# A change to a kernel

A Trainium2 kernel in raw Bass. Each change is traced through the code before it is run; then its result is given, and at the end why.

## The inputs

From the reference program:

~~~python
kernel_name = 'mk_flamingo_gated_d2_seqx_r4_6a0ac6'
~~~

The reference program's inputs, by name, type and shape:

~~~text
x: float32 [8, 512, 256]
ctx_1024: float32 [8, 512, 256]
mask_Bx1xS2_if1: int32 [8, 1, 512]
g_xattn: float32 [2]
g_ffn: float32 [2]
L0_xattn_wq: float32 [256, 256]
L0_xattn_bq: float32 [256]
L0_xattn_wk: float32 [256, 256]
L0_xattn_bk: float32 [256]
L0_xattn_wv: float32 [256, 256]
L0_xattn_bv: float32 [256]
L0_xattn_wo: float32 [256, 256]
L0_xattn_bo: float32 [256]
L0_ffn_wg: float32 [256, 8]
L0_ffn_fc1_w: float32 [8, 1024, 256]
L0_ffn_fc1_b: float32 [8, 1024]
L0_ffn_fc2_w: float32 [8, 1024, 256]
L0_ffn_fc2_b: float32 [8, 256]
L0_ffn_ln_gamma: float32 [256]
L0_ffn_ln_beta: float32 [256]
L1_xattn_q_map: float32 [256, 256]
L1_xattn_k_map: float32 [256, 256]
L1_xattn_v_map: float32 [256, 256]
L1_xattn_output_map: float32 [256, 256]
L1_ffn_weight: float32 [256, 256]
L1_ffn_bias: float32 [256]
~~~

## The kernel

This version passes the check below. Parts that the changes do not touch are left out, as marked.

~~~python
from contextlib import ExitStack
import concourse.bass as bass
from concourse import mybir
F32 = mybir.dt.float32
BF16 = mybir.dt.bfloat16
F32R = mybir.dt.float32r
I32 = mybir.dt.int32
ACT = mybir.ActivationFunctionType
ALU = mybir.AluOpType
AX = mybir.AxisListType
ds = bass.ds
P = 128
B, SEQ, D = 8, 512, 256
TPB = SEQ // P
NT = B * TPB
N = B * SEQ
KD = D // P
H, DH = 16, 16
G, HG = 4, 4
# ... lines 20 to 26 left out
VW = DH + 1
# ... lines 28 to 37 left out
class Values:
    def __init__(self, S, l):
        self.ctx = ExitStack()
        self.rows = self.ctx.enter_context(S.nc.sbuf_tensor(f"values{l}", [P, NT, H, VW], F32))
    def of(self, b):
        return self.rows[:, b * TPB:(b + 1) * TPB, :, 0:DH]
    def count_column(self, e):
        return e.memset(self.rows[:, :, :, DH:VW], 1.0)
def past(value):
    return not isinstance(value, int) or value > 0
def rounds(e, lag, lead=0):
    def run(body):
        for i in range(B + lag):
# ... lines 51 to 70 left out
def build(nc, a, out, stop=99):
    ctx = ExitStack()
    with ctx:
        S = Shared()
        S.nc, S.a, S.out, S.w = nc, a, out, {}
        S.sem = lambda name: ctx.enter_context(nc.semaphore(name))
        S.stage_sems, S.sems_ctx = [], ExitStack()
        def sb(name, shape, dt=F32):
            return ctx.enter_context(nc.sbuf_tensor(name, shape, dt))
# ... lines 80 to 82 left out
        S.X = sb("X", [P, NT, D])
        S.BIG = sb("BIG", [P, NT, D])
        S.ident = sb("ident", [P, P])
        S.identb = sb("identb", [P, P], BF16)
        S.onesb = sb("onesb", [P, P], BF16)
        S.triu = sb("triu", [P, P], BF16)
        S.rank8 = sb("rank8", [P, E])
        S.half = sb("half", [P, TPB])
        S.tg = sb("tg", [P, 4])
        S.w0 = sb("w0", [P, 4, KD, D])
# ... lines 93 to 101 left out
        S.b1T = sb("b1T", [P, E * KF])
        S.idx = sb("idx", [P, 2, NT])
        S.gate = sb("gate", [P, 2, NT])
        S.logit = sb("logit", [P, NT, E])
        S.slot_get = sb("slot_get", [P, SLOTS], I32)
        S.slot_put = sb("slot_put", [P, SLOTS], I32)
        S.amax = sb("amax", [P, B])
        S.wscale, S.wrscale = sb("wscale", [P, 1]), sb("wrscale", [P, 1])
        S.wquant = sb("wquant", [P, KD, D], BF16)
        S.qs = [dram(f"qs{l}", (H, 2, DH, N)) for l in range(2)]
        S.ks = [dram(f"ks{l}", (H, 2, DH, N)) for l in range(2)]
        S.key_centre = [dram(f"key_centre{l}", (8, N)) for l in range(2)]
        S.query_centre = dram("query_centre", (8, SEQ))
        S.outs = [dram(f"outs{l}", (B * G, HG, 32, SEQ)) for l in range(2)]
        S.normed = dram("normed", (N, D))
        S.ytok = dram("ytok", (E * CAP + 2 * N, D))
# ... lines 118 to 135 left out
    S.stage_sems = []
def setup(S):
    nc, a = S.nc, S.a
    ctx, sb, ps, sem = scope(S, "s")
    with ctx:
# ... lines 141 to 148 left out
        pw = [ps(f"pw{j}", [P, KD, KD, P]) for j in range(4)]
        pb = ps("pb", [P, E * KF])
        pv = ps("pv", [P, D])
        S.ld_c, S.ld_x = [sem(f"ld_c{j}") for j in range(2)], [sem(f"ld_x{j}") for j in range(3)]
        S.ld_m, S.ld_small = [sem(f"ld_m{j}") for j in range(2)], sem("ld_small")
# ... lines 154 to 156 left out
        with nc.Block() as block:
# ... lines 158 to 175 left out
            def _(e):
                e.memset(S.ident[:, :], 0.0).then_inc(id0, 1)
                e.memset(S.onesb[:, :], 1.0).then_inc(id0, 1)
                e.memset(S.half[:, :], -0.5).then_inc(idd, 1)
# ... lines 180 to 201 left out
            def _(e):
                e.wait_ge(ld_g, 32)
                e.activation(S.tg[:, :], gl[:, :], ACT.Tanh).then_inc(ev, 1)
                for j, w in enumerate(("wq0", "wk0", "wv0", "wo0")):
                    if past(4 * j + 4):
                        e.wait_ge(tr, 4 * j + 4)
                    e.activation(S.w[w][:, :, :], pw[j][:, :, :, :], ACT.Copy, scale=0.25 if w == "wq0" else 1.0).then_inc(ev, 1)
                e.wait_ge(tr, 17)
                e.activation(S.b1T[:, :], pb[:, :], ACT.Copy).then_inc(ev, 1)
            @block.vector
            def _(e):
# ... lines 213 to 222 left out
                e.tensor_tensor(mparts[:, 1, :], mf[:, 1, :], mparts[:, 0, :], ALU.subtract).then_inc(c.up(), 1)
# ... lines 224 to 242 left out
def load_tokens(S, e, b0, b1, count):
    e.dma_start(S.X[:, b0 * TPB:b1 * TPB, :], S.a["x"][b0:b1, :, :].rearrange("b (t p) c -> p (b t) c", p=P)).then_inc(count, 16)
class Norm:
    def __init__(self, S, sb, sem, n="", sets=2):
        self.S, self.sets = S, sets
# ... lines 248 to 262 left out
    def power(self, e, b, j):
# ... lines 264 to 268 left out
        e.tensor_tensor(self.rstd[j][:, :], self.var[j][:, :], self.S.half[:, :], ALU.pow).then_inc(self.powed, 1)
    def apply(self, e, b, j, src, dst):
# ... lines 271 to 274 left out
        for t in range(TPB):
            e.tensor_scalar(dst[:, t, :], src[:, t, :], self.mv[j][:, t, 0:1], self.rstd[j][:, t:t + 1],
                            ALU.subtract, ALU.mult).then_inc(self.normed, 1)
# ... lines 278 to 298 left out
class Inputs:
    def __init__(self, S, l):
        self.S, self.l, self.ctx = S, l, ExitStack()
# ... lines 302 to 314 left out
    def clear(self, e):
# ... lines 316 to 325 left out
    def load_half(self, e, b):
        if 2 <= b < 2 + 2 * EARLY_GROUPS:
            n, half = (b - 2) // 2, (b - 2) % 2
            e.wait_ge(self.blank[n], 2)
            load_group(self.S, self.l, e, n, self.q[n], self.k[n], self.ld[n], range(half * (LOADS // 2), (half + 1) * (LOADS // 2)))
def load_group(S, l, e, n, q, k, count, which):
    b, g = n // G, n % G
    at = slice(b * SEQ, (b + 1) * SEQ)
    lo, hi = CENTRE
    moves = [(k[lo:hi, :, :], S.key_centre[l][:, at].rearrange("s (o t) -> s o t", o=1).broadcast_to([hi - lo, 2, SEQ])),
             (q[lo:hi, :, :], S.query_centre[:, :].rearrange("s (o t) -> s o t", o=1).broadcast_to([hi - lo, 2, SEQ]))]
    for hh in range(2):
        r, heads = FIRST_ROW[hh], slice(g * HG + hh, (g + 1) * HG, 2)
        moves += [(k[r:r + 2 * DH, :, :], S.ks[l][heads, 0:2, :, at].rearrange("h s d t -> (s d) h t")),
                  (q[r + DH:r + 3 * DH, :, :], S.qs[l][heads, 0:2, :, at].rearrange("h s d t -> (s d) h t")),
                  (k[r + 2 * DH:r + 3 * DH, :, :], S.ks[l][heads, 0, :, at].rearrange("h d t -> d h t")),
                  (q[r:r + DH, :, :], S.qs[l][heads, 0, :, at].rearrange("h d t -> d h t"))]
# ... lines 343 to 349 left out
class Projection:
    def __init__(self, sem, name, dst, full, parts, stored):
        self.name, self.dst, self.full, self.parts, self.stored = name, dst, full, parts, stored
        self.depth = len(parts)
        self.done, self.taken, self.high, self.low = (sem(f"{x}_{name}") for x in ("done", "taken", "high", "low"))
    def cut_high(self, e, b, evictions):
        e.wait_ge(self.taken, (b + 1) * evictions)
        if b >= self.depth:
            e.wait_ge(self.stored[b % self.depth], 64 * (b // self.depth))
        e.activation(self.parts[b % self.depth][HI], self.full[:, :, :], ACT.Copy).then_inc(self.high, 1)
    def cut_low(self, e, b):
        hi, lo = self.parts[b % self.depth]
        e.wait_ge(self.high, b + 1)
        e.tensor_tensor(lo, self.full[:, :, :], hi, ALU.subtract).then_inc(self.low, 1)
# ... lines 364 to 390 left out
def project(S):
    nc, a = S.nc, S.a
    S.values = values = Values(S, 0)
    S.inputs = inputs = Inputs(S, 0)
    ctx, sb, ps, sem = scope(S, "p")
    with ctx:
# ... lines 397 to 405 left out
        pC, pH = ps("pC", [P, KD, SEQ]), ps("pH", [P, KD, SEQ])
        pJ = [ps(f"pJ{j}", [P, KD, SEQ]) for j in range(2)]
        one, counted = sem("one"), sem("counted")
# ... lines 409 to 422 left out
        with nc.Block() as block:
# ... lines 424 to 454 left out
            def _(e):
# ... lines 456 to 471 left out
                for b in range(B):
# ... lines 473 to 476 left out
                    if b:
                        e.wait_ge(q0.taken, b * KD)
# ... lines 479 to 482 left out
                    e.wait_ge(k0.taken, (b + 1) * KD)
# ... lines 484 to 487 left out
            def _(e):
                nb.power(e, 0, 0)
                values.count_column(e).then_inc(counted, 1)
                inputs.clear(e)
# ... lines 492 to 501 left out
            def _(e):
                e.activation(bq4[:, :], S.w["bq"][:, :], ACT.Copy, scale=0.25).then_inc(one, 1)
                e.wait_ge(one, 1)
                for n, j in enumerate(raw):
                    e.activation(w[j][HI], raw[j][:, :, :], ACT.Copy).then_inc(whi, 1)
                def high_context(b):
# ... lines 508 to 510 left out
                    e.activation(cT[HI][:, :, :], pC[:, :, :], ACT.Copy).then_inc(high_c, 1)
                def high_tokens(b):
# ... lines 513 to 515 left out
                    e.activation(hT[HI][:, :, :], pH[:, :, :], ACT.Copy).then_inc(high_h, 1)
                high_context(0)
                for b in range(B):
# ... lines 519 to 523 left out
                    e.activation(values.of(b), by_head(as_tokens(v0_bank(b))), ACT.Copy).then_inc(v_taken, 1)
# ... lines 525 to 527 left out
                    for t in range(KD):
                        e.activation(q0.full[:, t, :], q0_bank(b)[:, t, :], ACT.Identity, bias=bq4[:, t:t + 1]).then_inc(q0.taken, 1)
                    q0.cut_high(e, b, KD)
            @block.vector
            def _(e):
                def mask(b):
                    e.wait_ge(S.ld_m[b % 2], 16 * (b // 2 + 1))
                    if b:
                        e.wait_ge(k0.taken, b * KD)
                    e.tensor_scalar(mb[:, :], mask_buffer(S, b), 0.0, None, ALU.not_equal).then_inc(mke, 1)
                def stats(b):
                    e.wait_ge(S.ld_x[min(b, 2)], 16)
                    nb.stats(e, b, 0, S.X[:, ds(b * TPB, TPB), :])
                def apply(b):
                    if b:
                        e.wait_ge(turned_h, b)
                    nb.apply(e, b, 0, S.X[:, ds(b * TPB, TPB), :], hn)
                def low_context(b):
                    e.wait_ge(high_c, b + 1)
                    e.tensor_tensor(cT[LO][:, :, :], pC[:, :, :], cT[HI][:, :, :], ALU.subtract).then_inc(low_c, 1)
                def low_tokens(b):
                    e.wait_ge(high_h, b + 1)
                    e.tensor_tensor(hT[LO][:, :, :], pH[:, :, :], hT[HI][:, :, :], ALU.subtract).then_inc(low_h, 1)
                stats(0)
                for n, j in enumerate(raw):
                    e.wait_ge(whi, n + 1)
                    e.tensor_tensor(w[j][LO], raw[j][:, :, :], w[j][HI], ALU.subtract).then_inc(wlo, 1)
                low_context(0)
                apply(0)
                mask(0)
                for b in range(B):
                    low_tokens(b)
                    e.wait_ge(mke, b + 1)
                    e.wait_ge(k0.done, b + 1)
                    if b:
                        e.wait_ge(k0.low, b)
                    for t in range(KD):
                        e.scalar_tensor_tensor(out=k0.full[:, t, :], in0=k0_bank(b)[:, t, :], scalar=S.w["bk"][:, t:t + 1],
                                               in1=mb[:, :], op0=ALU.add, op1=ALU.mult).then_inc(k0.taken, 1)
                    if b + 1 < B:
                        stats(b + 1)
                        mask(b + 1)
                        low_context(b + 1)
                        apply(b + 1)
                q0.cut_low(e, B - 1)
def out_rows(S, b, g):
    r, kd = (g % 2) * HALF, g // 2
    return S.BIG[r:r + HALF, b * TPB + kd * KD:b * TPB + (kd + 1) * KD, :].rearrange("p t d -> p (t d)")
def attended(S, b, k, t):
    return S.BIG[:, b * TPB + k * KD:b * TPB + (k + 1) * KD, :].rearrange("p t d -> p (t d)")[:, t * P:(t + 1) * P]
EARLY_BATCHES = 6
EARLY, LATE = range(2)
class Division:
    ROWS = slice(0, EARLY_BATCHES * H), slice(EARLY_BATCHES * H, B * H)
    def __init__(self, S, l):
        self.S, self.ctx = S, ExitStack()
        sb = lambda name, shape, dt=F32: self.ctx.enter_context(S.nc.sbuf_tensor(f"d{l}_{name}", shape, dt))
        self.den, self.rec = sb("den", [P, SEQ]), sb("rec", [P, SEQ])
        self.parts = [sb(f"parts{j}", [P, SEQ], F32R) for j in range(2)]
        self.pick = sb("pick", [P, P, DH], F32R)
        self.back = [S.sem(f"d{l}_back{j}") for j in range(2)]
        self.inverted, self.high, self.low, self.picked, self.spread, self.scaled = (
            S.sem(f"d{l}_{x}") for x in ("inverted", "high", "low", "picked", "spread", "scaled"))
    def make_pick(self, e):
        e.tensor_copy(self.pick[:, :, :], self.S.ident[:, :].rearrange("p (h o) -> p h o", o=1).broadcast_to([P, P, DH])
                      ).then_inc(self.picked, 1)
    def invert(self, e, part):
        batches = (EARLY_BATCHES, B - EARLY_BATCHES)[part]
        e.wait_ge(self.back[part], 2 * 16 * G * batches)
        e.reciprocal(self.rec[self.ROWS[part], :], self.den[self.ROWS[part], :]).then_inc(self.inverted, 1)
    def cut_high(self, e, part):
        e.wait_ge(self.inverted, part + 1)
        e.activation(self.parts[HI][self.ROWS[part], :], self.rec[self.ROWS[part], :], ACT.Copy).then_inc(self.high, 1)
    def cut_low(self, e, part):
        rows = self.ROWS[part]
        e.wait_ge(self.high, part + 1)
        e.tensor_tensor(self.parts[LO][rows, :], self.rec[rows, :], self.parts[HI][rows, :], ALU.subtract).then_inc(self.low, 1)
    def scale(self, e, src, b, k):
        rows = self.S.BIG[:, b * TPB + k * KD:b * TPB + (k + 1) * KD, :].rearrange("p t d -> p (t d)")
        e.wait_ge(self.spread, b * KD + k + 1)
        e.tensor_tensor(rows, rows, src[:, :], ALU.mult).then_inc(self.scaled, 1)
    def spread_rows(self, e, out, b, k):
        if b == 0 and k == 0:
            e.wait_ge(self.picked, 1)
            e.wait_ge(self.low, 1)
        if b == EARLY_BATCHES and k == 0:
            e.wait_ge(self.low, 2)
        rows = self.ROWS[EARLY] if b < EARLY_BATCHES else slice(0, P)
        heads = P // DH
        row = b * H + k * heads
        pick = self.pick[rows, row:row + heads, :].rearrange("p h o -> p (h o)")
        e.matmul(out[:, :], pick, self.parts[HI][rows, :], start=True, stop=False)
        e.matmul(out[:, :], pick, self.parts[LO][rows, :], start=False, stop=True).then_inc(self.spread, 1)
def attention(S, l):
    nc = S.nc
    S.division = division = Division(S, l)
    ctx, sb, ps, sem = scope(S, f"a{l}")
    U = 2 * TPB
# ... lines 626 to 633 stand in the diff
        k = inputs.k + [sb(f"k{j}", [P, 2, SEQ], F32R) for j in range(EARLY_GROUPS, G)]
        v = S.values.rows
        pexp = [inputs.room[:, 2 * t:2 * t + 2, :].rearrange("p a (k t) -> p (a k) t", k=KD) for t in range(TPB)]
        nmax = [sb(f"nmax{j}", [P, COLS]) for j in range(2)]
# ... lines 638 to 645 stand in the diff
            ldw, wred, wvc = sem("ldw"), sem("wred"), sem("wvc")
            wmax, wmaxg, wmaxc, wrec = (sb(x, [P, 1]) for x in ("wmax", "wmaxg", "wmaxc", "wrec"))
        clear = sem("clear")
        blank = [sem(f"blank{j}") for j in range(EARLY_GROUPS, G)]
        ld_first = inputs.ld + [sem(f"ld_first{j}") for j in range(EARLY_GROUPS, G)]
        ld = [sem(f"ld{j}", keep=True) for j in range(G)]
        mrow = [sem(f"mrow{j}") for j in range(G)]
# ... lines 653 to 662 stand in the diff
            else:
                e.wait_ge(ld[n % G], 16 * LOADS * (n // G))
        with nc.Block() as block:
            @block.sync
            def _(e):
                def subtract_maxima(n):
                    j = n % G
                    e.wait_ge(nturned, n + 1)
                    if n >= G:
                        e.wait_ge(scored, (n - G + 1) * U)
                    rows = q[j][MAX_ROWS[0]:MAX_ROWS[1], :, :].bitcast(F32).rearrange("s p (t i c) -> s (p t) i c", i=P // BLOCK, c=BLOCK)
                    for i in range(P // BLOCK):
                        e.dma_start(rows[:, :, i, :], nT[n % 2][i * BLOCK:(i + 1) * BLOCK, :]).then_inc(mrow[j], 16)
                def store_outputs(n):
                    e.wait_ge(taken, n + 1)
                    e.dma_start(S.outs[l][n, :, :, :], osb[n % 2][:, :]).then_inc(oput[n % 2], 16)
                def load_outputs(n):
                    back = division.back[EARLY if n // G < EARLY_BATCHES else LATE]
                    e.wait_ge(oput[n % 2], 16 * (n // 2 + 1))
                    e.dma_start(out_rows(S, n // G, n % G), S.outs[l][n, :, 0:DH, :]).then_inc(back, 16)
                    e.dma_start(division.den[n * HG:(n + 1) * HG, :], S.outs[l][n, :, DH, :]).then_inc(back, 16)
                def load_first(n):
                    e.wait_ge(blank[n - EARLY_GROUPS], 2)
                    load_group(S, l, e, n, q[n], k[n], ld_first[n], range(LOADS))
                load_first(EARLY_GROUPS)
                if l == 1:
                    e.dma_start(S.w["wq0"][:, :, :], S.a["L1_ffn_weight"].rearrange("(t p) c -> p t c", p=P)).then_inc(ldw, 16)
                subtract_maxima(0)
                for n in range(EARLY_GROUPS + 1, G):
                    load_first(n)
                for n in range(NG):
                    if n + 1 < NG:
                        subtract_maxima(n + 1)
                    if n:
                        store_outputs(n - 1)
                    if n >= 2:
                        load_outputs(n - 2)
                store_outputs(NG - 1)
                load_outputs(NG - 2)
                load_outputs(NG - 1)
            @block.gpsimd
            def _(e):
                def load(n):
                    e.wait_ge(scored, (n - G + 1) * U)
                    load_group(S, l, e, n, q[n % G], k[n % G], ld[n % G], range(LOADS))
                for j in range(EARLY_GROUPS, G):
                    for x in (q, k):
                        e.memset(x[j][:, :, :].bitcast(F32), 0.0).then_inc(blank[j - EARLY_GROUPS], 1)
                division.make_pick(e)
# ... lines 712 to 719 stand in the diff
                        x = S.X[:, tiles(n // G), :]
                        e.tensor_tensor(x, x, over_tiles(S.w["bo_b"]), ALU.add).then_inc(added, 1)
                if l == 1:
                    e.wait_ge(wvc, 1)
                    e.partition_all_reduce(wmaxg[:, :], wmax[:, :], P, bass.bass_isa.ReduceOp.max).then_inc(wred, 1)
            @block.tensor
            def _(e):
                def max_unit(m):
                    n, i = m // U, m % U
# ... lines 729 to 795 stand in the diff
                        t, p = i // 2, i % 2
# ... lines 797 to 804 stand in the diff
            @block.vector
            def _(e):
                def reduce(m):
# ... lines 808 to 823 stand in the diff
                    e.transpose(nT[n % 2][:, :], nparts[n % 2][:, :].bitcast(F32)).then_inc(nturned, 1)
                def quantise_weight():
                    w, wv, wm, wa = (S.w[x] for x in ("wq0", "wv0", "wo0", "wk1"))
                    c = Chain(wvc)
                    e.wait_ge(ldw, 16)
                    e.tensor_reduce(wmax[:, :], w[:, :, :], AX.XY, ALU.max, apply_absolute_value=True).then_inc(c.up(), 1)
                    e.wait_ge(wred, 1)
                    e.tensor_scalar(wmaxc[:, :], wmaxg[:, :], 1e-12, None, ALU.max).then_inc(c.up(), 1)
                    e.wait_ge(c.sem, c.k)
                    e.reciprocal(wrec[:, :], wmaxc[:, :]).then_inc(c.up(), 1)
                    e.wait_ge(c.sem, c.k)
                    e.tensor_scalar(S.wscale[:, :], wrec[:, :], FP8_MAX, None, ALU.mult).then_inc(c.up(), 1)
                    e.wait_ge(c.sem, c.k)
                    e.reciprocal(S.wrscale[:, :], S.wscale[:, :]).then_inc(c.up(), 1)
                    e.tensor_scalar(wv[:, :, :], w[:, :, :], S.wscale[:, 0:1], None, ALU.mult).then_inc(c.up(), 1)
                    e.wait_ge(c.sem, c.k)
                    mask_exponent(e, wa[:, :, :], wv[:, :, :]).then_inc(c.up(), 1)
                    e.wait_ge(c.sem, c.k)
                    make_m(e, wm[:, :, :], wa[:, :, :]).then_inc(c.up(), 1)
                    e.wait_ge(c.sem, c.k)
# ... lines 844 to 855 stand in the diff
                division.cut_low(e, EARLY)
def tiles(b):
    return ds(b * TPB, TPB)
def turn(e, S, out, src):
    for k in range(KD):
        for t in range(TPB):
            last = e.transpose(out[:, k, t * P:(t + 1) * P], src[:, t, k * P:(k + 1) * P], S.ident[:, :])
    return last
def apply_weight(e, out, srcT, w):
    for t in range(TPB):
        for k in range(KD):
            last = e.matmul(out[:, t, :], srcT[:, k, t * P:(t + 1) * P], w[:, k, :], start=(k == 0), stop=(k == KD - 1))
    return last
def over_tiles(v, n=TPB):
    return v[:, :].rearrange("p (o d) -> p o d", o=1).broadcast_to([P, n, D])
def output_product(e, S, out, b, w):
    for t in range(TPB):
        for k in range(KD):
            last = e.matmul(out[:, t, :], attended(S, b, k, t), w[:, k, :], start=(k == 0), stop=(k == KD - 1))
    return last
def route(S):
    nc, division = S.nc, S.division
    ctx, sb, ps, sem = scope(S, "r")
    with ctx:
        hT = sb("hT", [P, KD, SEQ])
        nb = Norm(S, sb, sem)
        nb.use_shift(sb, sem)
        pH = ps("pH", [P, KD, SEQ])
        pY = [ps(f"pY{j}", [P, TPB, D]) for j in range(2)]
        pL = ps("pL", [P, TPB, E])
        pD = ps("pD", [P, SEQ])
        zeros, zeroed, cleared = sb("zeros", [P, ZROWS, D]), sem("zeroed"), sem("cleared")
        kept = sem("kept")
        yd, upd, trh, hte, ld, lkept = (sem(x) for x in ("yd", "upd", "trh", "hte", "ld", "lkept"))
        with nc.Block() as block:
            @block.tensor
            def _(e):
                def spread(b, k):
                    if b or k:
                        e.wait_ge(division.scaled, b * KD + k)
                    division.spread_rows(e, pD, b, k)
                def output(b):
                    e.wait_ge(division.scaled, (b + 1) * KD)
                    if b >= 2:
                        e.wait_ge(upd, b - 1)
                    output_product(e, S, pY[b % 2], b, S.w["wo0"]).then_inc(yd, 1)
                def turn_normed(b):
                    nb.wait(e, b)
                    if b:
                        e.wait_ge(hte, b)
                    turn(e, S, pH, S.BIG[:, tiles(b), :]).then_inc(trh, 1)
                def logits(b):
                    e.wait_ge(hte, b + 1)
                    if b:
                        e.wait_ge(lkept, b)
                    apply_weight(e, pL, hT, S.w["wg"]).then_inc(ld, 1)
                for b in range(2):
                    for k in range(KD):
                        spread(b, k)
                output(0)
                spread(2, 0)
                output(1)
                spread(2, 1)
                for b in range(B):
                    if b + 3 < B:
                        spread(b + 3, 0)
                    turn_normed(b)
                    if b + 2 < B:
                        output(b + 2)
                    if b + 3 < B:
                        spread(b + 3, 1)
                    logits(b)
            @block.scalar
            def _(e):
                def take_turned(b):
                    e.wait_ge(trh, b + 1)
                    if b:
                        e.wait_ge(ld, b)
                    e.activation(hT[:, :, :], pH[:, :, :], ACT.Copy).then_inc(hte, 1)
                division.cut_high(e, LATE)
                for b in range(-1, B):
                    if b >= 0:
                        take_turned(b)
                    if b + 1 < B:
                        nb.activate(e, b + 1, S.X[:, tiles(b + 1), :], S.BIG[:, tiles(b + 1), :])
# ... lines 941 to 958 left out
            def _(e):
# ... lines 960 to 963 left out
                for i in range(B + 2):
                    if i < B:
                        x = S.X[:, tiles(i), :]
# ... lines 967 to 985 left out
    S.values.ctx.close()
def place(S):
    nc = S.nc
    ctx, sb, ps, sem = scope(S, "l")
    QUARTERS, QT = 4, NT // 2
    sem = lambda name, keep=True: S.sem(f"l_{name}")
    S.fc = ExpertWeights(S)
    with ctx:
        S.onehot = sb("onehot", [P, 2 * E, NT], BF16)
# ... lines 995 to 998 left out
        sel, keep, at, t2, t3, c0, c1, place_of, key = (sb(x, [P, 2, NT]) for x in (
            "sel", "keep", "at", "t2", "t3", "c0", "c1", "place_of", "key"))
# ... lines 1001 to 1008 left out
        pC, pT = ps("pC", [P, 2 * E, NT]), ps("pT", [P, 2 * E, NT])
        pS = ps("pS", [P, 2, SLOTS])
        mm, ramps, vc, exd, chosen, scaled, marked, built, slotted = (sem(x) for x in (
            "mm", "ramps", "vc", "exd", "chosen", "scaled", "marked", "built", "slotted"))
        with nc.Block() as block:
            @block.tensor
            def _(e):
                e.wait_ge(chosen, 1)
                flat = S.onehot[:, :, :].rearrange("p e t -> p (e t)")
                e.matmul(pC[:, :, :].rearrange("p e t -> p (e t)"), S.triu[:, :], flat, start=True, stop=True).then_inc(mm, 1)
                e.matmul(pT[:, :, :].rearrange("p e t -> p (e t)"), S.onesb[:, :], flat, start=True, stop=True).then_inc(mm, 1)
# ... lines 1020 to 1035 left out
            def _(e):
                e.wait_ge(vc, 2)
                e.activation(ex[:, :, :], less[:, :, :], ACT.Exp).then_inc(exd, 1)
# ... lines 1039 to 1043 left out
            def _(e):
                c = Chain(vc)
                each_expert = lambda v: v.rearrange("p (t o) -> p t o", o=1).broadcast_to([P, NT, E])
                e.tensor_reduce(lmax[:, :], S.logit[:, :, :], AX.X, ALU.max).then_inc(c.up(), 1)
                e.wait_ge(c.sem, c.k)
                e.tensor_tensor(less[:, :, :], S.logit[:, :, :], each_expert(lmax[:, :]), ALU.subtract).then_inc(c.up(), 1)
                e.wait_ge(exd, 1)
                e.tensor_reduce(lsum[:, :], ex[:, :, :], AX.X, ALU.add).then_inc(c.up(), 1)
# ... lines 1052 to 1056 left out
                for kk in range(2):
                    e.tensor_reduce(top[:, kk, :], score[:, :, :], AX.X, ALU.max).then_inc(c.up(), 1)
# ... lines 1059 to 1064 left out
                    e.tensor_reduce(topr[:, kk, :], rank[:, :, :], AX.X, ALU.max).then_inc(c.up(), 1)
# ... lines 1066 to 1086 left out
                e.wait_ge(mm, 2)
# ... lines 1088 to 1096 left out
                e.tensor_tensor(loc[:, :, :], src[:, :, :], tot[:, :, :], ALU.subtract).then_inc(c.up(), 1)
# ... lines 1098 to 1105 left out
                for kk in range(2):
                    e.tensor_reduce(sel[:, kk, :], loc[:, kk * E:(kk + 1) * E, :].rearrange("p x t -> p t x"), AX.X, ALU.add).then_inc(c.up(), 1)
                e.wait_ge(c.sem, c.k)
                e.tensor_scalar(at[:, :, :], sel[:, :, :], -1.0, None, ALU.add).then_inc(c.up(), 1)
                e.wait_ge(c.sem, c.k)
                e.tensor_scalar(t2[:, :, :], at[:, :, :], 1.0 / P, -(P - 1) / (2.0 * P), ALU.mult, ALU.add).then_inc(c.up(), 1)
                e.tensor_scalar(keep[:, :, :], at[:, :, :], float(CAP), None, ALU.is_lt).then_inc(c.up(), 1)
# ... lines 1113 to 1117 left out
                e.scalar_tensor_tensor(out=c0[:, :, :], in0=c1[:, :, :], scalar=-float(P), in1=at[:, :, :],
# ... lines 1119 to 1175 left out
    S.sems_ctx = ExitStack()
class ExpertWeights:
    GROUPS = 4
    def __init__(self, S):
        self.S, self.ctx = S, ExitStack()
# ... lines 1181 to 1208 left out
    def take_fc1(self, e, n, x, w):
# ... lines 1210 to 1212 left out
        cut(e, self.w1T[x][HI][:, k, j0 * P:(j0 + 4) * P], self.w1T[x][LO][:, k, j0 * P:(j0 + 4) * P],
            self.pw[w % 2][:, :, :], self.wte, 2 * m)
    def take_fc1_high(self, e, n, x, w):
# ... lines 1216 to 1219 left out
        e.activation(self.w1T[x][HI][:, k, j0 * P:(j0 + 4) * P], self.pw[w % 2][:, :, :], ACT.Copy).then_inc(self.wte, 1)
    def take_fc1_low(self, e, n, x, w):
        m, k, j0 = n * self.GROUPS + w, w // 2, (w % 2) * 4
        e.wait_ge(self.wte, 2 * m + 1)
        e.tensor_tensor(self.w1T[x][LO][:, k, j0 * P:(j0 + 4) * P], self.pw[w % 2][:, :, :],
                        self.w1T[x][HI][:, k, j0 * P:(j0 + 4) * P], ALU.subtract).then_inc(self.wte, 1)
    def cut_fc2_high(self, e, n, x, w):
        m, at = n * self.GROUPS + w, slice(2 * w, 2 * w + 2)
# ... lines 1228 to 1231 left out
        e.activation(self.w2[x][HI][:, at, :], self.raw2[:, at, :], ACT.Copy).then_inc(self.w2e, 1)
    def cut_fc2_low(self, e, n, x, w):
        m, at = n * self.GROUPS + w, slice(2 * w, 2 * w + 2)
        e.wait_ge(self.w2e, 2 * m + 1)
        e.tensor_tensor(self.w2[x][LO][:, at, :], self.raw2[:, at, :], self.w2[x][HI][:, at, :], ALU.subtract).then_inc(self.w2e, 1)
    def cut_fc2(self, e, n, x, w):
# ... lines 1238 to 1240 left out
        at = slice(2 * w, 2 * w + 2)
        cut(e, self.w2[x][HI][:, at, :], self.w2[x][LO][:, at, :], self.raw2[:, at, :], self.w2e,
            2 * (n * self.GROUPS + w))
def cut(e, hi, lo, src, count, before):
# ... lines 1245 to 1247 left out
    e.tensor_tensor(lo, src, hi, ALU.subtract).then_inc(count, 1)
def experts(S):
    nc, a = S.nc, S.a
    ctx, sb, ps, sem = scope(S, "e")
    with ctx:
# ... lines 1253 to 1259 left out
        pX = ps("pX", [P, KD, CHUNK])
        pH = [ps(f"pH{j}", [P, 2, CHUNK]) for j in range(KF // 2)]
        pY = ps("pY", [P, 2, D])
# ... lines 1263 to 1266 left out
        S.yst = yst = [sem(f"yst{j}", keep=True) for j in range(2)]
# ... lines 1268 to 1277 left out
        with nc.Block() as block:
# ... lines 1279 to 1296 left out
            def _(e):
# ... lines 1298 to 1306 left out
                def body(e, i, last):
                    for x in range(2):
                        n = i * 2 + x
                        for ch in range(NCH):
# ... lines 1311 to 1317 left out
                            for q in range(HQ):
                                if past((m - 1) * HQ + q + 1):
                                    e.wait_ge(act, (m - 1) * HQ + q + 1)
                                for f in (2 * q, 2 * q + 1):
                                    for k in range(KD):
                                        for n_pass, (pl, pr) in enumerate(PASSES):
                                            mm = e.matmul(pH[q][:, f % 2, :], w1T[x][pl][:, k, f * P:(f + 1) * P],
                                                          rowsT[j][pr][:, k, :], start=(k == 0 and n_pass == 0),
                                                          stop=(k == KD - 1 and n_pass == 2))
                                mm.then_inc(up, 1)
# ... lines 1328 to 1336 left out
                            for t in range(2):
                                for f in range(KF):
# ... lines 1339 to 1341 left out
                                    for n_pass, (pl, pr) in enumerate(PASSES):
                                        mm = e.matmul(pY[:, t, :], hid[pl][:, f, t * P:(t + 1) * P], w2[x][pr][:, f, :],
                                                      start=(f == 0 and n_pass == 0), stop=(f == KF - 1 and n_pass == 2))
                            mm.then_inc(down, 1)
# ... lines 1346 to 1348 left out
            def _(e):
                def body(e, i, last):
                    for x in range(2):
                        n = i * 2 + x
                        for ch in range(NCH):
                            m = n * NCH + ch
                            for q in range(HQ):
# ... lines 1356 to 1369 left out
                                e.activation(hid[HI][:, 2 * q:2 * q + 2, :], full[q % 2][:, :, :], ACT.Copy).then_inc(hi, 1)
                pairs(body)(e)
            @block.vector
            def _(e):
                def take_rows(m, j):
                    if past(m + 1):
                        e.wait_ge(trr, m + 1)
                    cut(e, rowsT[j][HI][:, :, :], rowsT[j][LO][:, :, :], pX[:, :, :], rte, 2 * m)
                def body(e, i, last):
                    for x in range(2):
                        n = i * 2 + x
                        for ch in range(NCH):
# ... lines 1382 to 1384 left out
                            for q in range(HQ):
# ... lines 1386 to 1388 left out
                                e.tensor_tensor(hid[LO][:, 2 * q:2 * q + 2, :], full[q % 2][:, :, :],
                                                hid[HI][:, 2 * q:2 * q + 2, :], ALU.subtract).then_inc(lo, 1)
# ... lines 1391 to 1407 left out
            def _(e):
# ... lines 1409 to 1415 left out
                for m in range(E * NCH):
# ... lines 1417 to 1419 left out
                    if m < B:
                        x = S.X[:, tiles(m), :]
# ... lines 1422 to 1433 left out
def combine(S):
    nc = S.nc
    S.values = values = Values(S, 1)
    S.inputs = inputs = Inputs(S, 1)
    ctx, sb, ps, sem = scope(S, "c")
    with ctx:
# ... lines 1440 to 1448 left out
        pH, pQ = ps("pH", [P, KD, SEQ]), ps("pQ", [P, KD, SEQ])
        pC, pK = ps("pC", [P, KD, SEQ]), ps("pK", [P, KD, SEQ])
# ... lines 1451 to 1458 left out
        with nc.Block() as block:
            @block.gpsimd
            def _(e):
# ... lines 1462 to 1479 left out
                values.count_column(e).then_inc(counted, 1)
                inputs.clear(e)
# ... lines 1482 to 1493 left out
            def _(e):
                def low_queries(b):
                    hi, lo = q1[b % 2]
                    e.wait_ge(q_high, b + 1)
                    e.scalar_tensor_tensor(out=lo, in0=pQ[:, :, :], scalar=0.25, in1=hi,
                                           op0=ALU.mult, op1=ALU.subtract).then_inc(q_low, 1)
                for b in range(B):
                    x, acc = S.X[:, tiles(b), :], S.BIG[:, tiles(b), :]
# ... lines 1502 to 1510 left out
                    for t in range(TPB):
                        e.scalar_tensor_tensor(out=acc[:, t, :], in0=acc[:, t, :], scalar=nb1.mv[0][:, t, 0:1],
                                               in1=S.w["gamma_b"][:, :], op0=ALU.subtract, op1=ALU.mult).then_inc(centred, 1)
# ... lines 1514 to 1527 left out
            def _(e):
# ... lines 1529 to 1538 left out
                def values_of(b):
                    e.wait_ge(k1.taken, b + 1)
# ... lines 1541 to 1565 left out
            def _(e):
                def take_context(b):
# ... lines 1568 to 1570 left out
                    e.activation(cT[b % 2][:, :, :], pC[:, :, :], ACT.Copy).then_inc(taken_c, 1)
                def take_keys(b):
# ... lines 1573 to 1575 left out
                    e.activation(k1.full[:, :, :], pK[:, :, :], ACT.Copy).then_inc(k1.taken, 1)
                    k1.cut_high(e, b, 1)
                def take_values(b):
                    e.wait_ge(v_done, b + 1)
                    e.activation(values.of(b), by_head(as_tokens(pK)), ACT.Copy).then_inc(v_taken, 1)
                def normalise(b):
# ... lines 1582 to 1584 left out
                    for t in range(TPB):
                        e.activation(hn[:, t, :], S.X[:, b * TPB + t, :], ACT.Identity, bias=shift[b % 2][:, t:t + 1],
                                     scale=nb2.rstd[b % 2][:, t:t + 1]).then_inc(nb2.normed, 1)
                def take_turned(b):
# ... lines 1589 to 1591 left out
                    e.activation(hT[:, :, :], pH[:, :, :], ACT.Copy).then_inc(hte, 1)
                def high_queries(b):
# ... lines 1594 to 1596 left out
                    e.activation(q1[b % 2][HI], pQ[:, :, :], ACT.Copy, scale=0.25).then_inc(q_high, 1)
# ... lines 1598 to 1637 left out
def merge(S):
    nc, division = S.nc, S.division
    ctx, sb, ps, sem = scope(S, "m")
    with ctx:
        nb = Norm(S, sb, sem)
        nb.use_shift(sb, sem)
        pY = [ps(f"pY{j}", [P, TPB, D]) for j in range(2)]
        pD = [ps(f"pD{j}", [P, SEQ]) for j in range(KD)]
        pW = ps("pW", [P, KD, D], BF16)
        yd, upd, maxed, wtr, wte = (sem(x) for x in ("yd", "upd", "maxed", "wtr", "wte"))
        with nc.Block() as block:
# ... lines 1649 to 1670 left out
            def _(e):
                e.wait_ge(wtr, 1)
                e.activation(quantised_weight(S), pW[:, :, :], ACT.Copy).then_inc(wte, 1)
                division.cut_high(e, LATE)
                for b in range(B):
                    nb.activate(e, b, S.X[:, tiles(b), :], S.BIG[:, tiles(b), :])
# ... lines 1677 to 1681 left out
            def _(e):
# ... lines 1683 to 1685 left out
                def update(b):
                    x = S.X[:, tiles(b), :]
# ... lines 1688 to 1694 left out
                def greatest(b):
                    nb.wait(e, b)
                    e.tensor_reduce(S.amax[:, b:b + 1], S.BIG[:, tiles(b), :], AX.XY, ALU.max,
                                    apply_absolute_value=True).then_inc(maxed, 1)
# ... lines 1699 to 1712 left out
    S.values.ctx.close()
MAGIC = 1.5 * 2.0 ** 20
LEAST = 2.0 ** -6 * MAGIC
def quantise(S):
    nc = S.nc
    ctx, sb, ps, sem = scope(S, "q")
    with ctx:
# ... lines 1720 to 1731 left out
        pV = ps("pV", [P, KD, SEQ], BF16)
        pA, pB = ps("pA", [1, P]), ps("pB", [P, 1])
        pY = [ps(f"pY{j}", [P, TPB, D]) for j in range(2)]
# ... lines 1735 to 1739 left out
        with nc.Block() as block:
# ... lines 1741 to 1754 left out
            def _(e):
                def scale_rows(b):
                    if b >= 3:
                        e.wait_ge(added, b - 2)
                    e.activation(v[b % 3][:, :, :], S.BIG[:, tiles(b), :], ACT.Copy, scale=scale[:, 0:1]).then_inc(scaled, 1)
# ... lines 1760 to 1762 left out
                def take_turned(b):
# ... lines 1764 to 1766 left out
                    e.activation(vqT[b % 2][:, :, :], pV[:, :, :], ACT.Copy).then_inc(vte, 1)
# ... lines 1768 to 1809 left out
            def _(e):
# ... lines 1811 to 1815 left out
                def round_off(b):
# ... lines 1817 to 1825 left out
                    e.scalar_tensor_tensor(out=vq[j][:, :, :], in0=big[j][:, :, :], scalar=LEAST, in1=m[j][:, :, :],
                                           op0=ALU.subtract, op1=ALU.subtract).then_inc(rounded, 1)
                def output(b):
# ... lines 1829 to 1831 left out
                    e.scalar_tensor_tensor(out=o[b % 2][:, :, :], in0=pY[b % 2][:, :, :], scalar=inv[:, 0:1], in1=S.X[:, tiles(b), :],
                                           op0=ALU.mult, op1=ALU.add).then_inc(fin, 1)
                c = Chain(factored)
                e.tensor_reduce(am[:, :], S.amax[:, :], AX.X, ALU.max).then_inc(c.up(), 1)
                e.wait_ge(turned, 1)
                e.tensor_reduce(top[:, :], pA[:, :], AX.X, ALU.max).then_inc(c.up(), 1)
# ... lines 1838 to 1857 left out
                e.tensor_tensor(rest1[:, :], lift[:, :], lift1[:, :], ALU.subtract).then_inc(c.up(), 1)
# ... lines 1859 to 1862 left out
                e.tensor_tensor(rest2[:, :], rest1[:, :], lift2[:, :], ALU.subtract).then_inc(c.up(), 1)
# ... lines 1864 to 1893 left out
~~~

## The check

Each version is built for the chip and then run in the instruction-level simulator with its race detector on. The run must end, and the outputs must be finite and agree with the reference within bounds. A version can fail by a data race, a semaphore race, a deadlock, NaN or inf, wrong values, a read of memory that it has not written, or a refusal by the build. The simulator fills memory that was never written with NaN and refuses most reads of bytes that still belong to an earlier tile. The race detector takes semaphore waits and drains, with what follows from them, as order. Queue order serves between TensorE's matmuls and transposes, except in the row-tile case below; on another engine it does not order a compute instruction's write after an earlier compute instruction's read, whatever the distance. It also counts as data races, when nothing orders them, two engines on one PSUM bank and 32-partition quadrant, reads included; two matmuls from different row tiles of one tiling mode into one bank and quadrant; and two Pool instructions in which different Q7 cores both read or both write the same 16 partitions, the cores being counted from each operand's start partition. A wait on an engine's compute instruction covers its earlier compute instructions. Most reads of SBUF or PSUM bytes last written under another tensor's name are refused, padding included.

## Change 1, to the kernel above

~~~diff
--- before.py
+++ after.py
@@ -626,8 +626,8 @@
     NG = B * G
     COLS = HG * TPB
     BLOCK = 32
-    AHEAD = 2 * U - 2
-    PAIRED = NG * U - AHEAD
+    AHEAD = 2 * U
+    LAG = ((4, 0), (5, 1), (5, 2), (6, 3), (7, 4), (8, 5), (9, 6), (10, 7))
     with ctx:
         inputs = S.inputs
         q = inputs.q + [sb(f"q{j}", [P, 2, SEQ], F32R) for j in range(EARLY_GROUPS, G)]
@@ -638,8 +638,9 @@
         nparts = [sb(f"nparts{j}", [P, 2 * COLS], F32R) for j in range(2)]
         nT = [sb(f"nT{j}", [P, BLOCK]) for j in range(2)]
         osb = [sb(f"osb{j}", [P, SEQ]) for j in range(2)]
-        ring = [ps(f"ring{j}", [P, 2, SEQ]) for j in range(3)]
-        pout = [ps(f"pout{j}", [P, SEQ]) for j in range(2)]
+        scores = [ps(f"scores{j}", [P, 2, SEQ]) for j in range(2)]
+        tops = [ps(f"tops{j}", [P, SEQ]) for j in range(3)]
+        pout = ps("pout", [P, SEQ])
         if l == 0:
             biased, added = sem("biased"), sem("added")
         else:
@@ -653,10 +654,6 @@
         maxed, reduced, cut, nturned = (sem(x) for x in ("maxed", "reduced", "cut", "nturned"))
         scored, exped, summed, taken = (sem(x) for x in ("scored", "exped", "summed", "taken"))
         oput = [sem(f"oput{j}") for j in range(2)]
-        def max_bank(m):
-            return ring[(m if m < AHEAD else AHEAD + 2 * (m - AHEAD)) % 3]
-        def score_bank(s):
-            return ring[(AHEAD + 1 + 2 * s if s < PAIRED else AHEAD + PAIRED + s) % 3]
         def loaded(e, n):
             if n < G:
                 e.wait_ge(ld_first[n], 16 * LOADS)
@@ -712,8 +709,21 @@
                 if l == 0:
                     e.tensor_scalar(S.w["bo_b"][:, :], S.w["bo_b"][:, :], S.tg[:, 0:1], None, ALU.mult).then_inc(biased, 1)
                     e.wait_ge(biased, 1)
+                def cut_maxima(n):
+                    halves = nparts[n % 2][:, :].rearrange("p (x s c) -> p x s c", x=2, s=2)
+                    whole = nmax[n % 2][:, :].rearrange("p (x c) -> p x c", x=2)
+                    e.wait_ge(reduced, 2 * (n + 1) * U)
+                    if n >= 2:
+                        e.wait_ge(nturned, n - 1)
+                    e.tensor_copy(halves[:, :, 0, :], whole).then_inc(cut, 1)
+                    e.wait_ge(cut, 2 * n + 1)
+                    e.tensor_tensor(halves[:, :, 1, :], whole, halves[:, :, 0, :], ALU.subtract).then_inc(cut, 1)
+                cut_maxima(0)
+                cut_maxima(1)
                 inputs.wait_stored(e)
                 for n in range(NG):
+                    if n + 2 < NG:
+                        cut_maxima(n + 2)
                     if n + G < NG:
                         load(n + G)
                     if l == 0 and n % G == 1:
@@ -729,67 +739,52 @@
                     j, t, p = n % G, i // 2, i % 2
                     if i == 0:
                         loaded(e, n)
+                    if m:
+                        e.wait_ge(reduced, 2 * m - 1)
                     for hh in range(2):
                         at = slice(HALF * hh, HALF * (hh + 1))
-                        mm = e.matmul(max_bank(m)[:, hh, :], q[j][at, p, t * P:(t + 1) * P], k[j][at, p, :],
-                                      start=True, stop=True)
-                    mm.then_inc(maxed, 1)
-                def score_unit(n, i):
+                        e.matmul(tops[(2 * m + hh) % 3][:, :], q[j][at, p, t * P:(t + 1) * P], k[j][at, p, :],
+                                 start=True, stop=True).then_inc(maxed, 1)
+                def score_unit(s):
+                    n, i = s // U, s % U
                     j, t, p = n % G, i // 2, i % 2
                     if i == 0:
                         e.wait_ge(mrow[j], 16 * (P // BLOCK) * (n // G + 1))
+                    if s >= 2:
+                        e.wait_ge(exped, s - 1)
                     for hh in range(2):
                         at = slice(HALF * hh, HALF * (hh + 1))
-                        mm = e.matmul(score_bank(n * U + i)[:, hh, :], k[j][at, p, t * P:(t + 1) * P], q[j][at, p, :],
+                        mm = e.matmul(scores[s % 2][:, hh, :], k[j][at, p, t * P:(t + 1) * P], q[j][at, p, :],
                                       start=True, stop=True)
                     mm.then_inc(scored, 1)
-                def values(n, t, half):
-                    b, g = n // G, n % G
-                    if t == 0 and half == 0:
-                        if n >= 2:
-                            e.wait_ge(taken, n - 1)
+                def values(n, c):
+                    b, g, t, half = n // G, n % G, c // 2, c % 2
+                    if c == 0 and n:
+                        e.wait_ge(taken, n)
                     e.wait_ge(exped, n * U + 2 * t + 2)
                     at = slice(half * D, (half + 1) * D)
                     for h in range(HG):
-                        mm = e.matmul(pout[n % 2][32 * h:32 * h + VW, at], v[:, b * TPB + t, g * HG + h, :], pexp[t][:, h, at],
+                        mm = e.matmul(pout[32 * h:32 * h + VW, at], v[:, b * TPB + t, g * HG + h, :], pexp[t][:, h, at],
                                       start=(t == 0 and half == 0), stop=(t == TPB - 1 and half == 1))
                     mm.then_inc(summed, 1)
                 for m in range(AHEAD):
-                    if m >= 3:
-                        e.wait_ge(reduced, m - 2)
                     max_unit(m)
-                e.wait_ge(clear, 2)
-                e.wait_ge(reduced, AHEAD - 2)
-                max_unit(AHEAD)
-                for n in range(NG):
-                    for i in range(U):
-                        s = n * U + i
-                        if s < PAIRED:
-                            e.wait_ge(reduced, AHEAD + s)
-                        elif s == PAIRED + 1:
-                            e.wait_ge(reduced, NG * U)
-                        else:
-                            e.wait_ge(exped, s - 1 if s == PAIRED else s - 2)
-                        score_unit(n, i)
-                        if s + 1 < PAIRED:
-                            if s == 0:
-                                e.wait_ge(reduced, AHEAD)
-                            else:
-                                e.wait_ge(exped, s)
-                            max_unit(AHEAD + s + 1)
-                        if i >= 3:
-                            values(n, (i - 3) // 2, (i - 3) % 2)
-                        elif n:
-                            values(n - 1, (i + U - 3) // 2, (i + U - 3) % 2)
-                for i in range(U - 3, U):
-                    values(NG - 1, i // 2, i % 2)
+                e.wait_ge(clear, 1)
+                for s in range(NG * U + U):
+                    if s < NG * U:
+                        score_unit(s)
+                    if AHEAD + s < NG * U:
+                        max_unit(AHEAD + s)
+                    for lag, c in LAG:
+                        if (s - lag) % U == 0 and 0 <= (s - lag) // U < NG:
+                            values((s - lag) // U, c)
             @block.scalar
             def _(e):
                 def take_outputs(n):
                     e.wait_ge(summed, (n + 1) * U)
                     if n >= 2:
                         e.wait_ge(oput[n % 2], 16 * (n // 2))
-                    e.activation(osb[n % 2][:, :], pout[n % 2][:, :], ACT.Copy).then_inc(taken, 1)
+                    e.activation(osb[n % 2][:, :], pout[:, :], ACT.Copy).then_inc(taken, 1)
                 inputs.wait_stored(e)
                 for n in range(NG):
                     for i in range(U):
@@ -797,8 +792,8 @@
                         e.wait_ge(scored, n * U + i + 1)
                         if p == 0 and n:
                             e.wait_ge(summed, (n - 1) * U + 2 * t + 2)
-                        e.activation(pexp[t][:, 2 * p:2 * p + 2, :], score_bank(n * U + i)[:, :, :], ACT.Exp).then_inc(exped, 1)
-                        if i == 3 and n:
+                        e.activation(pexp[t][:, 2 * p:2 * p + 2, :], scores[i % 2][:, :, :], ACT.Exp).then_inc(exped, 1)
+                        if i == 2 and n:
                             take_outputs(n - 1)
                 division.cut_high(e, EARLY)
                 take_outputs(NG - 1)
@@ -808,16 +803,11 @@
                     n, t, p = m // U, m % U // 2, m % 2
                     if m % U == 0 and n >= 2:
                         e.wait_ge(cut, 2 * (n - 1))
-                    e.wait_ge(maxed, m + 1)
-                    e.tensor_reduce(nmax[n % 2][:, :].rearrange("p (x y t) -> p x y t", x=2, y=2)[:, :, p, t],
-                                    max_bank(m)[:, :, :], AX.X, ALU.max, negate=True).then_inc(reduced, 1)
+                    columns = nmax[n % 2][:, :].rearrange("p (x y t) -> p x y t", x=2, y=2)
+                    for hh in range(2):
+                        e.wait_ge(maxed, 2 * m + hh + 1)
+                        e.tensor_reduce(columns[:, hh, p, t:t + 1], tops[(2 * m + hh) % 3][:, :], AX.X, ALU.max, negate=True).then_inc(reduced, 1)
                 def turn_maxima(n):
-                    halves = nparts[n % 2][:, :].rearrange("p (x s c) -> p x s c", x=2, s=2)
-                    whole = nmax[n % 2][:, :].rearrange("p (x c) -> p x c", x=2)
-                    e.wait_ge(reduced, (n + 1) * U)
-                    e.tensor_copy(halves[:, :, 0, :], whole).then_inc(cut, 1)
-                    e.wait_ge(cut, 2 * n + 1)
-                    e.tensor_tensor(halves[:, :, 1, :], whole, halves[:, :, 0, :], ALU.subtract).then_inc(cut, 1)
                     if n >= 2:
                         e.wait_ge(mrow[(n - 2) % G], 16 * (P // BLOCK) * ((n - 2) // G + 1))
                     e.wait_ge(cut, 2 * n + 2)
@@ -844,12 +834,12 @@
                     e.tensor_tensor(wa[:, :, :], wv[:, :, :], wm[:, :, :], ALU.add).then_inc(c.up(), 1)
                     e.wait_ge(c.sem, c.k)
                     e.tensor_tensor(S.wquant[:, :, :], wa[:, :, :], wm[:, :, :], ALU.subtract).then_inc(c.up(), 1)
+                e.memset(pout[:, :], 0.0).then_inc(clear, 1)
                 for m in range(NG * U):
                     reduce(m)
-                    if m < 2:
-                        e.memset(pout[m][:, :], 0.0).then_inc(clear, 1)
-                    if m % U == U - 1:
-                        turn_maxima(m // U)
+                    if m and m % U == 0:
+                        turn_maxima(m // U - 1)
+                turn_maxima(NG - 1)
                 if l == 1:
                     quantise_weight()
                 division.invert(e, EARLY)
~~~

### Trace

1. The hunks, in order.
 - Constants: `AHEAD` goes from 14 to 16 (U = 2*TPB = 8), `PAIRED` goes, and the `LAG` table arrives.
 - PSUM: `ring` (3 x 4 KiB) and two `pout` become `scores` (2 x 4 KiB), `tops` (3 x 2 KiB) and one `pout` (2 KiB).
 - `max_bank` and `score_bank` are removed.
 - Pool gains `cut_maxima`, which uses `nmax`, `nparts`, `reduced`, `nturned` and `cut`.
 - TensorE: `max_unit` increments `maxed` per matmul, `score_unit` waits on `exped`, `values` waits on `taken` >= n, and the main loop is new.
 - ScalarE: reads of `scores[i % 2]` and `pout`, with `take_outputs` at i == 2.
 - VectorE: two reduces per unit, `turn_maxima` loses the cut, one `pout` memset, turning moved one reduce later.

2. Does PSUM still fit? Before, 12 + 4 = 16 KiB. After, 8 + 6 + 2 = 16 KiB, all 8 banks. Each matmul output is 512 fp32 or less and stays in one bank. The space is unchanged.

3. `tops` reuse. Let u = 2m+hh, bank u % 3. The next writer is u+3, from the other row tile because 3 is odd, so queue order is not enough. `max_unit(m)` does `e.wait_ge(reduced, 2 * m - 1)`.
 - m=1: u=2 is a fresh bank 2; u=3 takes bank 0 and needs the reduce of u=0. The wait is 1, which suffices.
 - m=2: u=4, 5 need reduces of u=1, 2; the wait is 3.
 - m=255: u=510, 511 need 508 reduces and 509 reduces; the wait is 509.
 Each reduce first waits `maxed` >= u+1, so the chain matmul, reduce, matmul is complete across row tiles. Within one m the two banks differ.

4. Can `maxed` >= 2m+1 be met by the hh=1 matmul first? The skill's TensorE page states that MATMULs start and complete in program order, also between concurrent tiles. The counts therefore name single instructions.

5. `scores` reuse: `scores[s % 2]`, and `if s >= 2: e.wait_ge(exped, s - 1)`. Unit s-2 raises `exped` to s-1, so the bank has been read. Bank hh always gets row tile hh. ScalarE reads `scores[i % 2]`; U is even, so i % 2 equals s % 2. No unit is mismatched.

6. `LAG` by hand for group n. c=0 runs at s=8n+4, c=1 and 2 at 8n+5, c=3 at 8n+6, c=4 at 8n+7, c=5 at 8n+8, c=6 at 8n+9, c=7 at 8n+10, and the next group's c=0 at 8n+12. The groups in `pout` never interleave. The c=0 matmul has start, clearing bits over its bank and quadrant; c=1 has bits clear on columns 256 to 511 and overwrites; the rest add. For n=31, c=7 is at s=258, inside range(264). All 8 parts are issued, so `summed` reaches 256.

7. Are `exped` waits in `values` reachable? c=0 needs 8n+2 with scores through 8n+4 issued; c=2 needs 8n+4 at 8n+5; c=4 needs 8n+6 at 8n+7; c=6 needs 8n+8 at 8n+9. Yes in each case, if ScalarE is not blocked on something later. ScalarE's `pexp` waits: unit 8n needs c=1 of n-1, issued at 8n-3; unit 8n+2 needs c=3, issued at 8n-2; unit 8n+4 needs c=5, issued at 8n; unit 8n+6 needs c=7, issued at 8n+2. All earlier.

8. Single `pout`: `values(n, 0)` waits `taken` >= n. `take_outputs(n-1)` comes after exp unit 8n+2 and needs `summed` 8n, whose last matmul is at s=8n+2, after score 8n+2. Getting there needs only `exped` 8n+1. ScalarE then copies, and TensorE at 8n+4 continues. For n=31, `take_outputs(31)` follows `division.cut_high(e, EARLY)`, which needs the inversion and so outputs of groups 0 to 23 only. Its wait on VectorE is taken up in step 11.

9. The memset of `pout`: VectorE issues it first, `clear` reaches 1, and TensorE waits `clear` 1 before the loop. Partitions 17 to 31 of each quadrant are therefore written under the name `pout` before ScalarE reads all 128.

10. Pool cut. Operands `nmax` and `nparts` are SBUF, so GpSimd's ban on PSUM is not touched. Pool already writes an F32R tile by `tensor_copy` in `make_pick`; a Pool subtract into F32R appears in no printed Pool block, and the skill names no rule against it. The views match: 32 columns as 2x2x8 against 16 as 2x8. All operands start at partition 0, so each core stays on its own 16 partitions, and `e.wait_ge(cut, 2 * n + 1)` separates copy and subtract.
 - Read of `nmax`: `reduced` >= 16(n+1), exactly all 16 reduces of groups up to n.
 - Overwrite of `nmax` at group n: `e.wait_ge(cut, 2 * (n - 1))` covers both cuts of n-2.
 - Overwrite of `nparts[n % 2]`: `nturned` >= n-1 is the transpose of n-2, which itself waited `cut` 2n-2.
 - `cut` has one incrementing engine now, as before.

11. Is there a cycle among Pool, VectorE, TensorE and Sync? Start: the prologue does max 0..15, needing groups 0 and 1. Group 1 is early or is issued by `load_first(EARLY_GROUPS)` before `subtract_maxima(0)`. VectorE finishes reduce(8), then `turn_maxima(0)` waits `cut` 2; Pool needs `reduced` 16, reached. Pool's `cut_maxima(1)` needs 32, reached after the turn with max 15. Score 0 then gets `mrow`.
 Middle: `turn_maxima(n)` sits after reduce(8n+8), whose max is issued at s=8n-8. By then scores up to 8n-8 are issued. Pool must have passed `load(n+1)`, in iteration n-3, which waits `scored` 8(n-2) = 8n-16: met. `mrow` of n-2 was needed for scores of n-2, already passed. So the turn completes, and score 8n finds `mrow` of n later. The fear that `cut_maxima(n+2)` before `load(n+4)` starves TensorE: the cut needs max 8n+23 at s=8n+7, while group n+4 is first needed at s=8n+16.
 Last: `cut_maxima(31)` is in iteration 29, needing max 255 at s=239; `turn_maxima(31)` follows the loop, then the inversion, then ScalarE's final copy. It closes without a loop.

12. Sync: iteration n issues `subtract_maxima(n+1)`, needing reduce(8n+16), whose max is at s=8n. Score 8n needs only iteration n-1's work. `store_outputs(n-1)` needs `taken` n, near s=8n+3. `osb` reuse keeps its `oput` wait.

13. Loads over `q[j]`, `k[j]`: Pool waits `scored` (n-G+1)*U, and group n-G's max units are earlier on TensorE. `subtract_maxima(n)` writes `q` only after `nturned`, thus after `cut`, `reduced` and every max read of group n. The unseen rows in `load_group` are not altered.

14. Shapes of the new reduce: input [P, 512], output `columns[:, hh, p, t:t + 1]` = [P, 1]; x is hh, y is p, as the old two-wide output placed them. `nT` reuse keeps its `mrow` wait. For l == 1, Pool's `wvc` wait comes after its loop, and VectorE reaches `quantise_weight` without needing it.

15. Weighing: no access was left without an order and no wait without an earlier source. The riskiest new access is the alternate-row-tile write into `tops`, closed by `e.wait_ge(reduced, 2 * m - 1)`; next is Pool's overwrite of `nparts`, closed by `e.wait_ge(nturned, n - 1)`. The leftover doubt is Pool's F32R subtract. The forecast is a pass.

Verdict before the run: it passes the check (chance of passing: 85 in 100).

### Result

The version passed the check. It also gave the right result on a Trainium2 chip.

## Why change 1 passed

A near version failed with a data race:

~~~text
PsumBankConflict: PSUM bank conflict (core 0): PE WRITE(a0_tops0) and the earlier PE WRITE(a0_tops0) both use PSUM bank 4, partitions 0-31, and nothing orders them: the earlier instruction is PE instruction #532 and engine PE is only synchronized with PE instructions through #531. PSUM collision: two Tensor Engine matmuls from different row tiles (stationary operands at SBUF partitions 0 and 64, tiling mode 64x128) write the same PSUM bank quadrant (partitions 0-127 and 0-127) without ordering. The PE array runs different row tiles of one tiling mode concurrently; on trn2 this is NRT error 1004 (PSUM_COLLISION) at 4 or more fp32 columns per matmul and silently wrong sums at 1-2 columns.
[cut]
~~~

From that version to this one:

~~~diff
--- before.py
+++ after.py
@@ -740,5 +740,5 @@
                     if i == 0:
                         loaded(e, n)
-                    if m >= 2:
+                    if m:
                         e.wait_ge(reduced, 2 * m - 1)
                     for hh in range(2):
~~~

The place most easily broken is the rotation of three `tops` banks under matmuls that alternate between two row tiles. The bank is `tops[(2 * m + hh) % 3]`, so u = 2m+hh returns to its bank at u+3, with the other `hh`. At m=1 the hh=1 matmul is u=3. It writes `tops0`, which u=0 wrote from the hh=0 row tile.

The rule comes from the check's text, the message and the PSUM page alike: queue order between TensorE writes does not serve across row tiles of one tiling mode into one bank and quadrant. An order has to come through a semaphore wait or an explicit drain. `e.wait_ge(reduced, 2 * m - 1)` gives it: at m=1 it waits for 1, the reduce of u=0, and that reduce had waited `maxed` >= 1.

The near version guards this wait with `if m >= 2:`, so m=1 has none. Its message reports two PE writes to `a0_tops0`, stationary operands at partitions 0 and 64, the earlier being PE #532, with PE synchronized only through #531. The later instruction is not numbered; the pair is likely u=0 and u=3, since the lines that differ change m=1 alone. From m=2 on both versions wait for 3, 5 and so on, up to 509 at m=255, which covers both reused banks each time.

This version also gave the right result on the chip. The near version on a chip: not run.

The trace in hindsight. The forecast was right. Step 3 decided it: it names the other row tile, says queue order is not enough, and computes the wait of 1 at m=1, the very trip the near version leaves open.

Step 8 has one false statement: "Getting there needs only `exped` 8n+1". Before the c=7 `values` at s=8n+2, TensorE also issues `max_unit(8n+18)` while such units remain, which waits `reduced` >= 16n+35, and score 8n waits on `mrow`. Steps 11 and 12 follow those chains, so the conclusion stands.

The doubt about Pool's subtract into F32R in steps 10 and 15 is settled: the build accepts it and the chip's result was right. Step 13 leaves the unseen rows of `load_group` alone as not altered.

To carry over. When a change rotates matmul outputs of alternating row tiles of one tiling mode over an odd number of PSUM banks, find the first trip on which a bank is reused and check that a semaphore wait or an explicit drain, not TensorE queue order, already covers it there.
